# A change to a kernel

A Trainium2 kernel in raw Bass for eight cores. Each change is traced through the code before it is run; then its result is given, and at the end why.

## The inputs

From the reference program:

~~~python
kernel_name = 'mk_early_fusion_d1_tok_img256_r4_07d63d'
~~~

The reference program's inputs, by name, type and shape, before any split over the cores:

~~~text
x: float32 [8, 1, 1024, 64]
txt: float32 [8, 512, 64]
L0_tok_d_gamma_batched: float32 [1024, 1024]
L0_tok_Wq: float32 [64, 64]
L0_tok_bq: float32 [64]
L0_tok_Wk: float32 [64, 64]
L0_tok_bk: float32 [64]
L0_tok_Wv: float32 [64, 64]
L0_tok_bv: float32 [64]
L0_tok_Wo: float32 [64, 64]
L0_tok_bo: float32 [64]
L0_tok_prelu_a: float32 []
L0_attn_fw_norm: float32 [64]
L0_attn_fw_in_proj: float32 [256, 64]
L0_attn_fw_conv_w: float32 [128, 4]
L0_attn_fw_conv_b: float32 [128]
L0_attn_fw_x_proj: float32 [36, 128]
L0_attn_fw_dt_w: float32 [128, 4]
L0_attn_fw_dt_b: float32 [128]
L0_attn_fw_A_log: float32 [128, 16]
L0_attn_fw_D: float32 [128]
L0_attn_fw_out_proj: float32 [64, 128]
L0_attn_bw_norm: float32 [64]
L0_attn_bw_in_proj: float32 [256, 64]
L0_attn_bw_conv_w: float32 [128, 4]
L0_attn_bw_conv_b: float32 [128]
L0_attn_bw_x_proj: float32 [36, 128]
L0_attn_bw_dt_w: float32 [128, 4]
L0_attn_bw_dt_b: float32 [128]
L0_attn_bw_A_log: float32 [128, 16]
L0_attn_bw_D: float32 [128]
L0_attn_bw_out_proj: float32 [64, 128]
L0_ffn_attention_mask: float32 [8, 1, 1, 1024]
L0_ffn_wr: float32 [64, 1]
L0_ffn_br: float32 [1]
L0_ffn_w1: float32 [64, 256]
L0_ffn_b1: float32 [256]
L0_ffn_w2: float32 [256, 64]
L0_ffn_b2: float32 [64]
~~~

## The kernel

This version passes the check below. Parts that the changes do not touch are left out, as marked.

~~~python
from contextlib import ExitStack
import concourse.bass as bass
import concourse.mybir as mybir
from concourse.alu_op_type import AluOpType as ALU
F32 = mybir.dt.float32
BF16 = mybir.dt.bfloat16
ACT = mybir.ActivationFunctionType
AX_X = mybir.AxisListType.X
NCORES = 8
P = 128
DM = 64
TI, TX = 1024, 512
L = TI + TX
NT, NI = L // P, TI // P
DI = 128
NS = 16
RK = 4
CH = 512
NC = L // CH
TC = CH // P
HID = 4 * DM
KK = L // 2 - 1
EPS = 1e-5
TAPS = 4
UNITS = [(1, 2), (0, 0), (0, 1), (1, 1), (0, 2), (1, 0)]
# ... lines 26 to 32 stand in the diff
PACK_MIX = [("w_o2", DM), ("b_o", DM), ("slope", 1), ("ident", P)]
PACK_SSM = [("in_x", 2 * DI), ("conv_w", 2 * 2 * DI), ("norm", 2), ("in_z", 2 * DI), ("bc", 2 * 2 * NS),
            ("out_w", 2 * DM), ("a_log", 2 * TPC), ("conv_b", 2),
# ... lines 36 to 41 left out
def at_least(eng, sem, value):
    if value > 0:
        eng.wait_ge(sem, value)
def build(nc, T, out):
    with ExitStack() as ctx:
        def sb(name, shape, dt=F32):
            return ctx.enter_context(nc.sbuf_tensor(name, shape, dt))
        def sem(name):
            return ctx.enter_context(nc.semaphore(name))
        psum = ctx.enter_context(nc.psum_tensor("psum", [P, 8, 512], F32))
        bank = [psum[:, i, :] for i in range(8)]
        W = {}
# ... lines 54 to 60 left out
        ident = W["ident"]
# ... lines 62 to 64 left out
        a_neg = sb("a_neg", [P, 2 * TPC])
# ... lines 66 to 68 left out
        resid = sb("resid", [P, NT, DM])
# ... lines 70 to 79 left out
        xl_t = front[:, 4 * 2 * CH:4 * 2 * CH + L]
        gamma = sb("gamma", [P, 2, NI, CH])
        y_first = gamma[:, 0, :, :].rearrange("p (s i) t -> p s i t", i=2)
        v_all = sb("v_all", [P, NI, DM])
        r_t = sb("r_t", [P, 2, CH])
# ... lines 85 to 95 stand in the diff
        delta = sb("delta", [P, 2, CH])
        soft = sb("soft", [P, CH])
        u_drive = sb("u_drive", [P, 2, 2, CH])
# ... lines 99 to 111 left out
        hid, y_t = carve(gamma[:, :, :, :].rearrange("p h s t -> p (h s t)"), 2 * L, L // 2)
        w_row = x_pair[:, 0:L]
        hid = hid.rearrange("p (g t) -> p g t", g=2)
        higher = states[:, 0:NT * L // 2].bitcast(BF16).rearrange("p (j t) -> p j t", j=NT)
# ... lines 116 to 123 stand in the diff
        mix_in, ssm_in = sem("mixer_weights_in"), sem("ssm_weights_in")
        dt_in, ffn_in = sem("dt_weights_in"), sem("ffn_weights_in")
        x_in, txt_in = sem("x_in"), sem("text_in")
        gamma_in = [sem(f"gamma_in{i}") for i in range(8)]
        fills = sem("constants_filled")
        pool_fills, zeros_set = sem("pool_constants_filled"), sem("zeros_set")
# ... lines 130 to 136 stand in the diff
        sc_mm, sc_mixed, ret_mm = sem("scores_multiplied"), sem("scores_mixed"), sem("retained_added")
        ret_copied, y_mm = sem("retained_copied"), sem("mixer_out_multiplied")
        halves_done, prelu = sem("prelu_halves_done"), sem("prelu_done")
        s1_done = sem("summed_up")
# ... lines 141 to 147 stand in the diff
        raw_mm, rep_mm = sem("raw_delta_multiplied"), sem("bc_multiplied")
# ... lines 149 to 154 left out
        decay_done, drive_done = sem("decay_done"), sem("drive_done")
        u_in, u_driven = [[sem(f"{n}{i}") for i in range(2)] for n in ("u_spread", "pool_drive_done")]
        scanned, part_done, state_added = sem("scanned"), sem("c_product"), sem("state_added")
        skip_mm, gated, out_mm, added = sem("skip_multiplied"), sem("gated"), sem("out_multiplied"), sem("out_added")
# ... lines 159 to 165 stand in the diff
        hid_mm, hid_done = sem("hidden_multiplied"), sem("hidden_done")
        ffn_mm, y_t_done = sem("ffn_multiplied"), sem("ffn_out_copied")
# ... lines 168 to 171 left out
        def tiles(c):
            return slice(TC * c, TC * (c + 1))
        def cols(c):
            return slice(CH * c, CH * (c + 1))
# ... lines 176 to 178 left out
        def pair(u, j):
            return PAIRS * u + j
# ... lines 181 to 189 left out
        def own(J):
            return sum(not by_pool(k) for k in range(J))
# ... lines 192 to 200 left out
        def last_unit(c):
            return max(k for k in range(NU) if UNITS[k][1] == c)
        def chunk_ready(c):
            return NORM_ORDER.index(c) + 1
# ... lines 205 to 207 left out
        TURN_BANK = {2: 5, 0: 7, 1: 7}
        SCORE_BANK = [0, 2, 2, 4, 4, 4, 4, 4]
        FIRST_MIXED = 3
        MIXING = NI - FIRST_MIXED
# ... lines 212 to 219 stand in the diff
            done = LN_STEPS + IMAGE_LN_STEPS * (n - 1)
            return done + (max(i - 7, 0) if i < LN_STEPS else IMAGE_LN_STEPS)
        def n3_at(m, i):
            own_sums = m == len(FINAL_ORDER) - 1
# ... lines 224 to 230 stand in the diff
            for i in range(8):
# ... lines 232 to 237 left out
            sp.dma_start(packs["ffn"][:, :], T["pack_ffn"]).then_inc(ffn_in, 16)
# ... lines 239 to 250 left out
            for lo, up, ready, value in ((TC, NT, final, 8), (0, TC, out_ready, 1)):
                sp.wait_ge(ready, value)
                sp.dma_start(out[lo * P:up * P, :].rearrange("(t p) d -> p t d", p=P), y_out[:, lo:up, :])\
                    .then_inc(out_stored, 16)
            sp.wait_ge(out_stored, 32)
# ... lines 256 to 261 stand in the diff
            g_.memset(zeros[:, :], 0.0).then_inc(zeros_set, 1)
            def finish_delta(u):
                pool.wait_ge(slog_done, u + 1)
                pool.wait_ge(relu_done, u + 1)
                g_.tensor_tensor(delta[:, u % 2, :], delta[:, u % 2, :], soft[:, :], ALU.add).then_inc(delta_done, 1)
            def delta_x(u):
# ... lines 268 to 270 left out
                at_least(pool, du_mm, 2 * own(pair(u - 1, 0)))
# ... lines 272 to 277 stand in the diff
                pool.wait_ge(c_copied, u + 1)
                if J >= PAIRS:
# ... lines 280 to 285 left out
                    pool.wait_ge(s1_done, 2)
# ... lines 287 to 298 stand in the diff
                                 ALU.mult).then_inc(part_done, 1)
            def half_c_product(u, j):
                J, (d, _) = pair(u, j), UNITS[u]
                pool.wait_ge(scanned, 2 * J + 1)
                pool.wait_ge(state_added, 2 * (J - 3))
                g_.tensor_tensor(y_part(J)[:, 0, :], states_of(d, 2 * j), c_all[:, u % 2, :], ALU.mult).then_inc(part_done, 1)
            def drive_product(u, slot):
                pool.wait_ge(u_in[slot], 32 * (u + 1))
                pool.wait_ge(b_copied, u + 1)
# ... lines 308 to 313 stand in the diff
            for d in (1, 0):
                for k in range(2):
                    o = (2 * d + k) * NS
                    g_.tensor_copy(bc_w[:, d, k, :].rearrange("p (o n) -> p o n", o=8),
                                   W["bc"][:, o:o + NS].rearrange("p (o n) -> p o n", o=1).to_broadcast([P, 8, NS]))\
# ... lines 319 to 324 stand in the diff
                        half_c_product(u, j)
                    if u == 0 and j == 4:
                        g_.memset(xl_t[:, :], 1.0).then_inc(ones_row, 1)
# ... lines 328 to 332 left out
                        drive_product(u, 0)
# ... lines 334 to 340 stand in the diff
            g_.tensor_tensor(y_out[:, 0:TC, :], y_out[:, 0:TC, :], x_sum[:, 0:TC, :], ALU.add).then_inc(out_ready, 1)
        @block.scalar
        def _(act):
            a = nc.scalar
            act.dma_start(resid[:, NI:NT, :], T["txt"].rearrange("p (t d) -> p t d", d=DM)).then_inc(txt_in, 16)
# ... lines 346 to 352 stand in the diff
            def queries(i):
                act.wait_ge(q_mm, i + 1)
                a.activation(q_ext[:, cols(i)], bank[i][:, :], ACT.Copy).then_inc(q_copied, 1)
            def values():
                act.wait_ge(v_mm, 1)
                a.activation(v_all[:, :, :], bank[4][:, :].rearrange("p (s d) -> p s d", s=NI), ACT.Copy).then_inc(v_copied, 1)
            def retained(hh):
                act.wait_ge(ret_mm, NI * (hh + 1))
                a.activation(r_t[:, hh, :], Y_BANK[:, :], ACT.Copy).then_inc(ret_copied, 1)
            def sum_up(target, x, func, done, **kw):
                for t in range(TC):
                    last = a.activation(target[t], x[t], func, **{k: f[t] if k in ("bias", "accum_out") else f for k, f in kw.items()})
# ... lines 365 to 375 left out
            def mean_and_squares(c):
# ... lines 377 to 380 left out
                sum_up([x_sq[:, c, t, :] for t in range(TC)], tokens_of(resid, c), ACT.Square, var_done,
                       bias=each(stat[:, c, MEAN, :]), accum_out=each(stat[:, c, VAR, :]))
            def variance(c):
                act.wait_ge(var_done, c + 1)
                a.activation(stat[:, c, VE, :], stat[:, c, VAR, :], ACT.Copy, scale=1.0 / DM, bias=EPS)
                a.activation(stat[:, c, VE + 1, :], stat[:, c, VAR, :], ACT.Copy, scale=(1.0 + EPS) / DM, bias=EPS * EPS)\
                    .then_inc(ve_done, 1)
            def middle(c):
                sum_up([x_mid[:, c, t, :] for t in range(TC)], tokens_of(resid, c), ACT.Identity, middle_done,
                       bias=each(stat[:, c, MEAN, :]))
            def new_resid(c):
                n = chunk_ready(c) - 1
                act.wait_ge(ln, ln_at(n, LN_STEPS))
                act.wait_ge(middle_done, c + 1)
                for t in range(TC):
# ... lines 396 to 410 stand in the diff
                a.activation(x_pair[0:DM, 3 + CH * c:3 + CH * (c + 1)], bank[TURN_BANK[c]][0:DM, :], ACT.Copy)
                a.activation(x_pair[DM:P, 2 + CH * c:2 + CH * (c + 1)], bank[TURN_BANK[c]][DM:P, :], ACT.Copy).then_inc(xn_copied, 1)
            def silu_x(u, source):
                d, c = UNITS[u]
                act.wait_ge(conv_mm, u + 1)
                a.activation(xc[:, d, cols(c)], source[:, :], ACT.Silu, bias=W["conv_b"][:, d:d + 1]).then_inc(silu_done, 1)
# ... lines 417 to 447 left out
            def b_copy(u):
# ... lines 449 to 452 left out
                a.activation(b_all[:, u % 2, :], SIDE[:, :], ACT.Copy).then_inc(b_copied, 1)
            def c_copy(u):
                act.wait_ge(c_mm, u + 1)
                at_least(act, part_done, pair(u - 1, 0))
                a.activation(c_all[:, u % 2, :], SIDE[:, :], ACT.Copy).then_inc(c_copied, 1)
            def decays(J):
                u, j = divmod(J, PAIRS)
                d, _ = UNITS[u]
                for i in range(2):
# ... lines 462 to 477 stand in the diff
            nc.scalar.preload_act_table_set("natural_log_exp_and_others")
# ... lines 479 to 492 stand in the diff
                act.wait_ge(out_mm, u + 1)
                if u == NU - 1:
                    act.wait_ge(n3, n3_at(2, 3))
# ... lines 496 to 498 left out
                else:
                    a.activation(resid[:, tiles(c), :], o[:, 0:TC * DM].rearrange("p (t d) -> p t d", t=TC), ACT.Copy)\
                        .then_inc(added, 1)
            def mean_and_squares3(m):
                c = FINAL_ORDER[m]
                act.wait_ge(added, last_unit(c) + 1)
                a.activation(stat3[:, MEAN, tiles(c)], stat3[:, S1, tiles(c)], ACT.Copy, scale=-1.0 / DM).then_inc(mean3_done, 1)
# ... lines 506 to 511 stand in the diff
            def turned(m):
                c = FINAL_ORDER[m]
                act.wait_ge(turned3, m + 1)
                act.wait_ge(ones_row, 1)
                for odd in range(2):
                    a.activation(xl_t[0:DM, cols(c)].rearrange("p (t o q) -> p t o q", o=2, q=P)[:, :, odd, :],
                                 SIDE[DM * odd:DM * (odd + 1), 0:2 * P].rearrange("p (t q) -> p t q", q=P),
                                 ACT.Copy).then_inc(xt_copied, 1)
            def weight_row(m):
                act.wait_ge(row_mm, m + 1)
                a.activation(w_row[:, cols(FINAL_ORDER[m])], bank[ROW_BANK[m]][:, :], ACT.Copy).then_inc(row_copied, 1)
            c_copy(0)
            decays(1)
            retained(0)
# ... lines 526 to 534 stand in the diff
            normed(0)
# ... lines 536 to 544 left out
            mean_and_squares(1)
# ... lines 546 to 552 stand in the diff
            z_copy(1)
            for u in range(1, NU):
# ... lines 555 to 562 stand in the diff
                    if (u, j) == (NU - 2, 6):
# ... lines 564 to 571 stand in the diff
                        z_copy(2)
# ... lines 573 to 590 left out
                    if (u, j) == (NU - 1, 2):
                        mean_and_squares3(1)
# ... lines 593 to 602 stand in the diff
                    a.activation(hid[:, hg, cols(FINAL_ORDER[m])], bank[HID_BANKS[m][hg]][:, :], ACT.Gelu_apprx_tanh,
                                 bias=W["b_1"][:, hg:hg + 1]).then_inc(hid_done, 1)
            def ffn_out(m):
                c = FINAL_ORDER[m]
                act.wait_ge(ffn_mm, m + 1)
                for odd in range(2):
                    rows = slice(DM * odd, DM * (odd + 1))
                    last = a.activation(y_t[rows, c * 256:(c + 1) * 256].rearrange("p (t q) -> p t q", q=P),
# ... lines 611 to 626 stand in the diff
            t_ = nc.tensor
            def mm(o, lhsT, rhs, start=True, stop=True, **kw):
                return t_.matmul(o, lhsT, rhs, start=start, stop=stop, **kw)
# ... lines 630 to 651 left out
            def mixer_out(hh):
# ... lines 653 to 656 left out
                mm(o[:, 0:TC * DM], ident, W["b_o"].rearrange("p (o d) -> p o d", o=1).to_broadcast([P, TC, DM]), stop=False)
                for i in range(TC):
                    last = mm(o[:, i * DM:(i + 1) * DM], r_t[:, hh, i * P:(i + 1) * P], W["w_o2"], start=False, stop=i == TC - 1)
# ... lines 660 to 666 stand in the diff
                    pe.wait_ge(z_copied, 2)
                for q in range(TC):
                    last = t_.transpose(bank[TURN_BANK[c]][:, q * P:(q + 1) * P], x_rms[:, c, q, :, :].rearrange("p a d -> p (a d)"), ident)
                last.then_inc(xn_turned, 1)
            def conv_z(u):
# ... lines 672 to 674 left out
                if u == 0:
# ... lines 676 to 682 stand in the diff
                at_least(pe, added, u - 2)
                mm(SIDE[:, :], gate_w[:, d, :], x_pair[:, at:at + CH]).then_inc(z_mm, 1)
            def conv_x(u, target):
                d, c = UNITS[u]
                o = CH * c + (0 if d == 0 else 3)
                pe.wait_ge(xn_copied, needs(d, c))
# ... lines 689 to 695 stand in the diff
                    pe.wait_ge(z_copied, u + 1)
                mm(target[:, :], tap_w[:, d, 0, :], x_pair[:, o:o + CH], stop=False)
                mm(target[:, :], tap_w[:, d, 1, :], x_pair[:, o + 2:o + 2 + CH], start=False).then_inc(conv_mm, 1)
            def raw_delta(u):
# ... lines 700 to 703 left out
                mm(SIDE[:, :], delta_w[:, d, :], xc[:, d, cols(c)]).then_inc(raw_mm, 1)
            def b_rows(u):
                d, c = UNITS[u]
                pe.wait_ge(relu_done, u + 1)
                mm(SIDE[:, :], bc_w[:, d, 0, :], xc[:, d, cols(c)]).then_inc(rep_mm, 1)
            def c_rows(u):
                d, c = UNITS[u]
                pe.wait_ge(b_copied, u + 1)
                mm(SIDE[:, :], bc_w[:, d, 1, :], xc[:, d, cols(c)]).then_inc(c_mm, 1)
            def stood(u):
                _, c = UNITS[u]
# ... lines 715 to 721 stand in the diff
                    pe.wait_ge(resid_done, c + 1)
                at_least(pe, added, u)
                mm(o[:, 0:TC * DM], ident, resid[:, tiles(c), :], stop=False)
            def project(u):
# ... lines 726 to 738 left out
                for i in range(TC):
                    last = mm(o[:, i * DM:(i + 1) * DM], y_gate[:, i * P:(i + 1) * P], W["out_w"][:, d * DM:(d + 1) * DM],
# ... lines 741 to 768 left out
            def spread_du(J, i):
# ... lines 770 to 780 left out
                spread(bank[DU_BANK + i], J, i, du[:, u % 2, :], turn_of(u)).then_inc(du_mm, 1)
            def skip(u):
                d, c = UNITS[u]
# ... lines 784 to 790 stand in the diff
                kk, s = (2 * j + i) // NSTRIP, strip(J, i)
                pe.wait_ge(part_done, J + 1)
# ... lines 793 to 796 left out
            def prepare_delta():
                pe.wait_ge(dt_in, 16)
                for d in range(2):
                    last = mm(SIDE[:, d * DI:(d + 1) * DI], W["xp_dt"][0:RK, d * DI:(d + 1) * DI],
# ... lines 801 to 810 left out
            for s in range(NI):
                last = mm(bank[4][:, s * DM:(s + 1) * DM], x_t[:, s * P:(s + 1) * P], W["w_v"])
# ... lines 813 to 830 left out
            def turn3(m):
                c = FINAL_ORDER[m]
                pe.wait_ge(n3, n3_at(m, N3_STEPS))
                pe.wait_ge(added, (NU - 2, NU - 1, NU - 1)[m])
                at_least(pe, row_copied, min(m, 1) + (m == 1))
                at_least(pe, xt_copied, 2 * m)
                for q in range(2):
                    t = TC * c + 2 * q
# ... lines 839 to 845 stand in the diff
                    pe.wait_ge(added, NU - 1)
                if m == 2:
                    pe.wait_ge(gated, NU)
                for q in range(TC):
                    t = TC * FINAL_ORDER[m] + q
# ... lines 851 to 856 stand in the diff
                    spread_du(K, i)
# ... lines 858 to 901 left out
            for J in range(PAIRS, END):
# ... lines 903 to 949 left out
                if u == NU - 1:
# ... lines 951 to 954 left out
                    if 2 <= j < 6:
# ... lines 956 to 975 stand in the diff
                for hg in range(2):
                    last = mm(bank[HID_BANKS[m][0]][:, :], W["w_2"][:, hg * P:(hg + 1) * P], hid[:, hg, cols(c)],
                              start=hg == 0, stop=hg == 1)
                last.then_inc(ffn_mm, 1)
            def turn_out(m):
                pe.wait_ge(y_t_done, m + 1)
# ... lines 982 to 988 stand in the diff
                pe.wait_ge(compared, k + 1)
                for t in range(lo, up):
                    last = mm(bank[3][:, t:t + 1], higher[:, j, t * P:(t + 1) * P], ones_b[:, 0:1],
                              start=False, stop=k == len(PIECES) - 1, skip_group_check=True)
# ... lines 993 to 1007 stand in the diff
                ranks(k)
# ... lines 1009 to 1017 left out
        def _(dve):
# ... lines 1019 to 1026 left out
            def mix(p):
# ... lines 1028 to 1032 left out
                v.tensor_tensor(mixed[:, at, :], gamma[:, hh, s:s + 2, :], psum[:, b:b + 2, :], ALU.mult).then_inc(sc_mixed, 1)
            def prelu_and_sum(hh):
                dve.wait_ge(halves_done, hh + 1)
                dve.wait_ge(slope_set, 1)
                v.scalar_tensor_tensor(resid[:, tiles(hh), :], y_under[:, :, :], slope_neg[:, 0:1], y_over[:, :, :], ALU.mult, ALU.add)\
# ... lines 1038 to 1057 stand in the diff
                    lambda: v.tensor_reduce(st(S1), x, AX_X, ALU.add),
                    lambda: v.tensor_scalar(st(MEAN), st(S1), 1.0 / DM, None, ALU.mult),
                    lambda: v.tensor_tensor(xm, x, over(st(MEAN), DM), ALU.subtract),
                    lambda: v.tensor_tensor(xn, xm, xm, ALU.mult),
# ... lines 1062 to 1068 stand in the diff
                ]
                assert len(steps) == LN_STEPS
                for i, step in enumerate(steps):
                    at_least(dve, ln, ln_at(0, i))
# ... lines 1073 to 1100 stand in the diff
                u = J // PAIRS
                dve.wait_ge(b_copied, u + 1)
                dve.wait_ge(du_mm, 2 * own(J) + 2)
                if own_back(J, 3) is not None:
                    dve.wait_ge(scanned, 2 * own_back(J, 3) + 2)
                v.tensor_tensor(drive[:, own(J) % 3, :, :], psum[:, DU_BANK:DU_BANK + 2, :],
                                b_all[:, u % 2, :].rearrange("p (o t) -> p o t", o=1).to_broadcast([P, 2, CH]),
                                ALU.mult).then_inc(drive_done, 1)
# ... lines 1109 to 1152 left out
            def steps_of(norm_steps, n):
                for _ in range(n):
                    next(norm_steps)
            def taps(d):
                v.scalar_tensor_tensor(
# ... lines 1158 to 1160 left out
                    W["conv_w"][:, d * 2 * DI:(d + 1) * 2 * DI].rearrange("p (o c) -> p o c", o=2), ALU.mult, ALU.mult)\
                    .then_inc(prep_v, 1)
# ... lines 1163 to 1176 stand in the diff
                v.tensor_scalar(diag_w[:, d, :], ident, W["skip_d"][:, d:d + 1], None, ALU.mult).then_inc(prep_v, 1)
            steps_of(norm_2, 2)
# ... lines 1179 to 1186 stand in the diff
                own_sums = m == len(FINAL_ORDER) - 1
                def st(k):
                    return stat3[:, k, tiles(c)]
                todo = [
                    lambda: v.tensor_reduce(st(S1), x, AX_X, ALU.add),
                    lambda: v.tensor_scalar(st(MEAN), st(S1), 1.0 / DM, None, ALU.mult),
                    lambda: v.tensor_tensor(y, x, over(st(MEAN), DM), ALU.subtract),
                    lambda: v.tensor_tensor(sq, y, y, ALU.mult),
                    lambda: v.tensor_reduce(st(VAR), sq, AX_X, ALU.add),
# ... lines 1196 to 1225 stand in the diff
                    last = v.scalar_tensor_tensor(hi[:, j * P:(j + 1) * P], w_row[:, j * P:(j + 1) * P], w, W["before"],
                                                  ALU.is_le, ALU.mult, accum_out=row_sum[:, 0, j:j + 1])
                at = slice(max(lo, j + 1) * P, up * P)
                if at.start < at.stop:
                    slot = 1 if up == NT else 2
                    last = v.tensor_scalar(hi[:, at], w_row[:, at], w, 0.0, ALU.is_le, ALU.add,
                                           accum_out=row_sum[:, slot, j:j + 1])
                last.then_inc(compared, 1)
            def last_c_product():
# ... lines 1235 to 1237 left out
                dve.wait_ge(scanned, 2 * J + 2)
# ... lines 1239 to 1245 stand in the diff
                mix(FIRST_MIXED + J)
                if J == 2:
# ... lines 1248 to 1270 left out
            for J in range(PAIRS, END):
# ... lines 1272 to 1276 left out
                    image_norm(1)
# ... lines 1278 to 1296 stand in the diff
                return stat3[:, k, :]
            dve.wait_ge(compared, len(PIECES))
            q = st3(Q)
            v.tensor_tensor(q, row_sum[:, 0, :], W["threshold"], ALU.add).then_inc(final, 1)
            for i in (1, 2):
                dve.wait_ge(final, i)
                v.tensor_tensor(q, q, row_sum[:, i, :], ALU.add).then_inc(final, 1)
            dve.wait_ge(final, 3)
            dve.wait_ge(ranked, len(PIECES))
            v.tensor_tensor(q, bank[3][:, 0:NT], q, ALU.is_lt).then_inc(final, 1)
            dve.wait_ge(final, 4)
            v.tensor_tensor(q, q, st3(WT), ALU.mult).then_inc(final, 1)
# ... lines 1309 to 1315 stand in the diff
            v.tensor_tensor(y_out[:, TC:NT, :], y_out[:, TC:NT, :], x_sum[:, TC:NT, :], ALU.add).then_inc(final, 1)
# ... lines 1317 to 1323 left out
def layouts(I):
# ... lines 1325 to 1329 left out
    def both(n):
        return [np.asarray(I[f"L0_attn_{d}_{n}"]) for d in ("fw", "bw")]
# ... lines 1332 to 1389 left out
~~~

## The check

Each version is built for the chip and then run in the instruction-level simulator with its race detector on. The run must end, and the outputs must be finite and agree with the reference within bounds. A version can fail by a data race, a semaphore race, a deadlock, NaN or inf, wrong values, a read of memory that it has not written, or a refusal by the build. The simulator fills memory that was never written with NaN and refuses most reads of bytes that still belong to an earlier tile.

## Change 1, to the kernel above

~~~diff
--- before.py
+++ after.py
@@ -26,7 +26,7 @@
 NU = len(UNITS)
 NORM_ORDER = [2, 0, 1]
 FINAL_ORDER = [1, 2, 0]
-HID_BANKS = [(0, 1), (2, 4), (0, 1)]
+HID_BANKS = [(4, 5), (0, 1), (4, 2)]
 TPC, NSTRIP, PAIRS = 16, 4, 8
 FIRST_ROWS = 96
 PACK_FIRST = [("x_t", TI), ("w_qq", 2 * DM), ("w_kk", 2 * DM), ("w_v", DM)]
@@ -85,11 +85,12 @@
         y_over = sb("y_over", [P, TC, DM])
         y_under = sb("y_under", [P, TC, DM])
         slope_neg = sb("slope_neg", [P, 1])
+        minus_half = sb("minus_half", [P, 2, TC])
         x_mid = sb("x_mid", [P, NC, TC, DM])
         x_sq = sb("x_sq", [P, NC, TC, DM])
         x_rms = sb("x_rms", [P, NC, TC, 2, DM])
-        stat = sb("stat", [P, NC, 15, TC])
-        S1, MEAN, VAR, VE, LOG, R0, NW, RSTD, SLOPE, MIDDLE = 0, 1, 2, 3, 5, 7, 9, 11, 13, 14
+        stat = sb("stat", [P, NC, 9, TC])
+        S1, MEAN, VAR, VE, RSTD, SLOPE, MIDDLE = 0, 1, 2, 3, 5, 7, 8
         x_pair = sb("x_pair", [P, L + 8])
         xc = sb("xc", [P, 2, L])
         sz = sb("sz", [P, 2, L])
@@ -116,8 +117,8 @@
         xl, sq3 = (b[:, :, :, :].rearrange("p c t d -> p (c t) d") for b in (x_mid, x_sq))
         x_sum, y_out = (b.rearrange("p (t d) -> p t d", t=NT) for b in
                         carve(x_rms[:, :, :, :, :].rearrange("p c t a d -> p (c t a d)"), *[NT * DM] * 2))
-        stat3 = sb("stat3", [P, 12, NT])
-        WT, Q, DOT = 4, 6, 8
+        stat3 = sb("stat3", [P, 8, NT])
+        WT, Q, DOT = 4, 6, 7
         row_sum = sb("row_sum", [P, 3, NT])
         ones_b = sb("ones_b", [P, P], BF16)
         zero_b = sb("zero_b", [P, NT], BF16)
@@ -130,7 +131,7 @@
         prep_v, slope_set = sem("weights_scaled"), sem("slope_negated")
         prep_mm = sem("delta_weights_multiplied")
         prep_a = sem("weights_copied")
-        a_exp = sem("a_exponential")
+        a_exp, a_set = sem("a_exponential"), sem("a_negated")
         pick_done = sem("pick_filled")
         k_mm, k_copied, q_mm, q_copied = sem("k_multiplied"), sem("k_copied"), sem("q_multiplied"), sem("q_copied")
         v_mm, v_copied = sem("v_multiplied"), sem("v_copied")
@@ -141,7 +142,7 @@
         mean_done, var_done, ve_done = sem("mean_done"), sem("squares_summed"), sem("variance_done")
         middle_done, resid_done = sem("middle_subtracted"), sem("resid_done")
         ln = sem("norm_step")
-        ln_log, ln_exp = sem("norm_log"), sem("norm_exp")
+        rooted = sem("norm_roots_done")
         xn_turned, xn_copied = sem("normed_turned"), sem("normed_copied")
         z_mm, z_copied, z_done = sem("gate_multiplied"), sem("gate_copied"), sem("gate_silu_done")
         conv_mm, silu_done = sem("conv_multiplied"), sem("silu_done")
@@ -159,7 +160,7 @@
         ones_row = sem("row_of_ones")
         n3 = sem("norm3_step")
         mean3_done, var3_done, middle3_done = sem("norm3_mean_done"), sem("norm3_squares_summed"), sem("norm3_middle_subtracted")
-        n3_log, n3_exp = sem("norm3_log"), sem("norm3_exp")
+        ve3_done, rooted3 = sem("norm3_variance_done"), sem("norm3_roots_done")
         x_summed = sem("x_summed")
         turned3, xt_copied = sem("turned3"), sem("xl_turned_copied")
         row_mm, row_copied = sem("weight_row_multiplied"), sem("weight_row_copied")
@@ -212,8 +213,8 @@
         PIECES = [*((j, j, NT) for j in (TC, TC + 1)), *((j, TC, NT) for j in range(TC)),
                   *((j, j, NT) for j in range(TC + 2, NT)), *((j, j, TC) for j in range(TC))]
         ROW_BANK = [7, 7, 6]
-        LN_STEPS, N3_STEPS, SUMS = 14, 15, 5
-        IMAGE_LN_STEPS = 6
+        LN_STEPS, N3_STEPS, SUMS = 10, 11, 6
+        IMAGE_LN_STEPS = 2
         def ln_at(n, i):
             if n == 0:
                 return i
@@ -224,7 +225,7 @@
             return (N3_STEPS - SUMS) * m + (i if own_sums else max(i - SUMS, 0))
         NORM_AHEAD = {2: ln_at(1, LN_STEPS), 8: ln_at(2, LN_STEPS)}
         DL_BANK, DU_BANK, Y_BANK, SIDE = 0, 4, bank[6], bank[7]
-        LAST_OUT = bank[5]
+        LAST_OUT, Y_OUT = bank[2], (bank[5], bank[1])
         @block.sync
         def _(sp):
             sp.dma_start(front[0:FIRST_ROWS, 0:first_w], T["first"]).then_inc(x_in, 16)
@@ -256,6 +257,7 @@
         @block.gpsimd
         def _(pool):
             g_ = nc.gpsimd
+            g_.memset(minus_half[:, :, :], -0.5).then_inc(pool_fills, 1)
             g_.memset(x_pair[:, :], 0.0)
             g_.memset(zero_b[:, :], 0.0)
             g_.memset(ones_b[:, :], 1.0).then_inc(pool_fills, 1)
@@ -272,6 +274,20 @@
                 for slot in range(2):
                     at_least(pool, u_in[slot], 32 * (u - 1))
                 g_.tensor_tensor(du[:, u % 2, :], delta[:, u % 2, :], xc[:, d, cols(c)], ALU.mult).then_inc(du_done, 1)
+            def roots(n):
+                c = NORM_ORDER[n]
+                if n == 0:
+                    pool.wait_ge(ln, ln_at(0, 7))
+                else:
+                    pool.wait_ge(ve_done, n)
+                g_.tensor_tensor(stat[:, c, RSTD:RSTD + 2, :], stat[:, c, VE:VE + 2, :], minus_half[:, :, :], ALU.pow).then_inc(rooted, 1)
+            def roots3(m):
+                c = FINAL_ORDER[m]
+                if m < len(FINAL_ORDER) - 1:
+                    pool.wait_ge(ve3_done, m + 1)
+                else:
+                    pool.wait_ge(n3, n3_at(m, 6))
+                g_.tensor_tensor(stat3[:, RSTD, tiles(c)], stat3[:, VE, tiles(c)], minus_half[:, 0, :], ALU.pow).then_inc(rooted3, 1)
             def c_product(u, j):
                 J, (d, _) = pair(u, j), UNITS[u]
                 pool.wait_ge(scanned, 2 * J + 2)
@@ -287,12 +303,8 @@
                 if J in NORM_AHEAD:
                     pool.wait_ge(ln, NORM_AHEAD[J])
                 if u == NU - 2 and j == 7:
-                    pool.wait_ge(n3, n3_at(0, 8))
-                if u == NU - 1 and j == 0:
                     pool.wait_ge(n3, n3_at(0, N3_STEPS))
                 if u == NU - 1 and j == 4:
-                    pool.wait_ge(n3, n3_at(1, 8))
-                if u == NU - 1 and j == 5:
                     pool.wait_ge(n3, n3_at(1, N3_STEPS))
                 g_.tensor_tensor(y_part(J), states_of(d, 2 * j, 2),
                                  c_all[:, u % 2, :].rearrange("p (o t) -> p o t", o=1).to_broadcast([P, 2, CH]),
@@ -308,6 +320,8 @@
                 o = u_drive[:, slot, :, :]
                 g_.tensor_tensor(o, o, b_all[:, u % 2, :].rearrange("p (o t) -> p o t", o=1).to_broadcast([P, 2, CH]),
                                  ALU.mult).then_inc(u_driven[slot], 1)
+            pool.wait_ge(pool_fills, 1)
+            roots(0)
             pool.wait_ge(ssm_in, 16)
             g_.tensor_copy(pick[:, :, :], W["fold"].rearrange("p (m o) -> p m o", o=1).to_broadcast([P, 32, NS]))\
                 .then_inc(pick_done, 1)
@@ -319,6 +333,14 @@
                         .then_inc(pick_done, 1)
             for u in range(NU):
                 for j in range(PAIRS):
+                    if (u, j) == (0, 2):
+                        roots(1)
+                    if (u, j) == (0, 6):
+                        roots(2)
+                    if (u, j) == (NU - 2, 7):
+                        roots3(0)
+                    if (u, j) == (NU - 1, 4):
+                        roots3(1)
                     if pair(u, j) < NU * PAIRS - 1:
                         c_product(u, j)
                     else:
@@ -334,7 +356,10 @@
                     if j == (3 if u == 0 else 4) and len(pool_pairs(u)) > 1:
                         drive_product(u, 1)
             for m, c in enumerate(FINAL_ORDER):
+                if m == len(FINAL_ORDER) - 1:
+                    roots3(m)
                 pool.wait_ge(n3, n3_at(m, N3_STEPS))
+                pool.wait_ge(added, last_unit(c) + 1)
                 g_.tensor_tensor(x_sum[:, tiles(c), :], resid[:, tiles(c), :], xl[:, tiles(c), :], ALU.add).then_inc(x_summed, 1)
             pool.wait_ge(x_summed, NC)
             pool.wait_ge(final, 6)
@@ -346,7 +371,7 @@
             act.dma_start(packs["mix"][:, :], T["pack_mix"]).then_inc(mix_in, 16)
             act.dma_start(packs["dt"][0:RK, :], T["pack_dt"]).then_inc(dt_in, 16)
             act.dma_start(packs["ssm"][:, :], T["pack_ssm"]).then_inc(ssm_in, 16)
-            nc.scalar.preload_act_table_set("natural_log_exp_and_others")
+            nc.scalar.preload_act_table_set("silu_and_others")
             def keys():
                 act.wait_ge(k_mm, 1)
                 a.activation(k_ext[:, cols(0)], bank[2][:, :], ACT.Copy).then_inc(k_copied, 1)
@@ -396,15 +421,6 @@
                     last = a.activation(resid[:, TC * c + t, :], x_mid[:, c, t, :], ACT.Identity,
                                         scale=stat[:, c, SLOPE, t:t + 1], bias=stat[:, c, MIDDLE, t:t + 1])
                 last.then_inc(resid_done, 1)
-            def root(c):
-                n = chunk_ready(c) - 1
-                if n == 0:
-                    act.wait_ge(ln, ln_at(0, 7))
-                else:
-                    act.wait_ge(ve_done, c + 1)
-                a.activation(stat[:, c, LOG:LOG + 2, :], stat[:, c, VE:VE + 2, :], ACT.Ln).then_inc(ln_log, 1)
-                act.wait_ge(ln_log, n + 1)
-                a.activation(stat[:, c, R0:R0 + 2, :], stat[:, c, LOG:LOG + 2, :], ACT.Exp, scale=-0.5).then_inc(ln_exp, 1)
             def normed(c):
                 n = chunk_ready(c) - 1
                 act.wait_ge(xn_turned, n + 1)
@@ -462,16 +478,13 @@
                     act.wait_ge(dl_mm, 2 * J + i + 1)
                     o, n = bank[DL_BANK + 2 * (J % 2) + i], d * TPC + 2 * j + i
                     a.activation(o[:, :], o[:, :], ACT.Exp, scale=a_neg[:, n:n + 1]).then_inc(decay_done, 1)
-            act.wait_ge(pool_fills, 1)
+            act.wait_ge(pool_fills, 2)
             keys()
-            root(2)
             queries(0)
             queries(1)
+            normed(2)
             act.wait_ge(ssm_in, 16)
-            a.activation(a_neg[:, :], W["a_log"], ACT.Exp).then_inc(a_exp, 1)
-            normed(2)
             values()
-            nc.scalar.preload_act_table_set("silu_and_others")
             act.wait_ge(prep_mm, 1)
             a.activation(delta_w[:, :, :], SIDE[:, 0:2 * DI].rearrange("p (d c) -> p d c", d=2), ACT.Copy).then_inc(prep_a, 1)
             silu_x(0, Y_BANK)
@@ -479,14 +492,11 @@
             raw(0)
             softplus(0)
             b_copy(0)
-            act.wait_ge(prep_v, 3)
+            a.activation(a_neg[:, :], W["a_log"], ACT.Exp).then_inc(a_exp, 1)
+            act.wait_ge(a_exp, 1)
+            a.activation(a_neg[:, :], a_neg[:, :], ACT.Copy, scale=-1.0).then_inc(a_set, 1)
+            act.wait_ge(a_set, 1)
             decays(0)
-            def root3(m):
-                c = FINAL_ORDER[m]
-                act.wait_ge(n3, n3_at(m, 6))
-                a.activation(stat3[:, LOG, tiles(c)], stat3[:, VE, tiles(c)], ACT.Ln).then_inc(n3_log, 1)
-                act.wait_ge(n3_log, m + 1)
-                a.activation(stat3[:, R0, tiles(c)], stat3[:, LOG, tiles(c)], ACT.Exp, scale=-0.5).then_inc(n3_exp, 1)
             def copy_out(u):
                 _, c = UNITS[u]
                 o = SIDE if u < NU - 1 else LAST_OUT
@@ -506,6 +516,8 @@
                 act.wait_ge(mean3_done, m + 1)
                 sum_up(tokens_of(sq3, c), tokens_of(resid, c), ACT.Square, var3_done,
                        bias=each(stat3[:, MEAN, tiles(c)]), accum_out=each(stat3[:, VAR, tiles(c)]))
+                act.wait_ge(var3_done, m + 1)
+                a.activation(stat3[:, VE, tiles(c)], stat3[:, VAR, tiles(c)], ACT.Copy, scale=1.0 / DM, bias=EPS).then_inc(ve3_done, 1)
             def middle3(m):
                 c = FINAL_ORDER[m]
                 sum_up(tokens_of(xl, c), tokens_of(resid, c), ACT.Identity, middle3_done, bias=each(stat3[:, MEAN, tiles(c)]))
@@ -526,9 +538,8 @@
             decays(2)
             relus(0)
             mean_and_squares(0)
+            variance(0)
             decays(3)
-            variance(0)
-            root(0)
             middle(0)
             z_copy(0)
             decays(4)
@@ -546,7 +557,6 @@
             decays(8)
             c_copy(1)
             variance(1)
-            root(1)
             middle(1)
             decays(9)
             new_resid(0)
@@ -555,8 +565,6 @@
                 for j in range(PAIRS):
                     if (u, j) == (1, 1):
                         session(2)
-                    if (u, j) == (NU - 1, 5):
-                        root3(1)
                     if (u, j) == (NU - 2, 5):
                         copy_out(u - 1)
                         mean_and_squares3(0)
@@ -564,8 +572,6 @@
                         middle3(0)
                     if pair(u, j) + 2 < NU * PAIRS:
                         decays(pair(u, j) + 2)
-                    if (u, j) == (NU - 2, 7):
-                        root3(0)
                     if (u, j) == (1, 0):
                         normed(1)
                     if (u, j) == (1, 4):
@@ -593,10 +599,6 @@
                         middle3(1)
                     if u + 2 < NU and j == 6:
                         z_copy(u + 2)
-                    if u == NU - 1 and j == 6:
-                        weight_row(1)
-                    if u == NU - 1 and j == 7:
-                        turned(1)
             def hidden(m):
                 for hg in range(2):
                     act.wait_ge(hid_mm, 2 * m + hg + 1)
@@ -611,16 +613,18 @@
                                         bank[HID_BANKS[m][0]][rows, :].rearrange("p (t o q) -> p t o q", o=2, q=P)[:, :, odd, :],
                                         ACT.Identity, bias=W["b_2"][rows, 0:1])
                 last.then_inc(y_t_done, 1)
+            nc.scalar.preload_act_table_set("gelu_apprx_tanh_and_others")
+            weight_row(1)
+            act.wait_ge(part_done, pair(NU - 2, PAIRS - 1) + 1)
+            hidden(0)
+            turned(1)
+            hidden(1)
             copy_out(NU - 1)
-            root3(2)
-            nc.scalar.preload_act_table_set("gelu_apprx_tanh_and_others")
-            hidden(0)
+            ffn_out(0)
             weight_row(2)
             turned(2)
-            hidden(1)
-            ffn_out(0)
+            ffn_out(1)
             hidden(2)
-            ffn_out(1)
             ffn_out(2)
         @block.tensor
         def _(pe):
@@ -660,7 +664,7 @@
                 last.then_inc(y_mm, 1)
             def turn(c):
                 n = chunk_ready(c) - 1
-                pe.wait_ge(ln, ln_at(n, 12))
+                pe.wait_ge(ln, ln_at(n, 8))
                 if c == 0:
                     pe.wait_ge(z_copied, 1)
                 if c == 1:
@@ -676,7 +680,7 @@
                     pe.wait_ge(prep_v, 2)
                     pe.wait_ge(halves_done, 1)
                 if u == 1:
-                    pe.wait_ge(prep_v, 7)
+                    pe.wait_ge(prep_v, 6)
                     pe.wait_ge(c_copied, 2)
                 if u == 2:
                     pe.wait_ge(c_copied, 3)
@@ -689,7 +693,7 @@
                 if u == 0:
                     pe.wait_ge(prep_v, 1)
                 if u == 1:
-                    pe.wait_ge(prep_v, 7)
+                    pe.wait_ge(prep_v, 6)
                 if u == 2:
                     pe.wait_ge(z_copied, 2)
                 if u > 2:
@@ -715,7 +719,7 @@
                 if u < NU - 1:
                     o = SIDE
                 else:
-                    pe.wait_ge(drive_done, own(NU * PAIRS))
+                    pe.wait_ge(scanned, 2 * NU * PAIRS)
                     o = LAST_OUT
                 pe.wait_ge(ln, ln_at(0, LN_STEPS))
                 if c < TI // CH:
@@ -784,7 +788,7 @@
                 at_least(pe, gated, u)
                 if u == 0:
                     pe.wait_ge(halves_done, 2)
-                pe.wait_ge(prep_v, 7)
+                pe.wait_ge(prep_v, 6)
                 mm(Y_BANK[:, :], diag_w[:, d, :], xc[:, d, cols(c)], skip_group_check=True).then_inc(skip_mm, 1)
             def add_state(J, i):
                 u, j = divmod(J, PAIRS)
@@ -839,7 +843,7 @@
                     last = t_.transpose(SIDE[:, q * P:(q + 1) * P], xl[:, t:t + 2, :].rearrange("p t d -> p (t d)"), ident)
                 last.then_inc(turned3, 1)
             def weight_rows(m):
-                pe.wait_ge(n3, n3_at(m, 14))
+                pe.wait_ge(n3, n3_at(m, 10))
                 if m == 0:
                     pe.wait_ge(xt_copied, 2)
                 if m == 1:
@@ -851,6 +855,20 @@
                     last = mm(bank[ROW_BANK[m]][:, q * P:(q + 1) * P], stat3[:, WT, t:t + 1].to_broadcast([P, P]), ident)
                 last.then_inc(row_mm, 1)
             END = NU * PAIRS
+            def hidden(m):
+                pe.wait_ge(ffn_in, 16)
+                pe.wait_ge(ones_row, 1)
+                pe.wait_ge(xt_copied, 2 * m + 2)
+                if m == 0:
+                    pe.wait_ge(drive_done, own(END))
+                if m == 1:
+                    pe.wait_ge(scanned, 2 * (END - 1))
+                if m == 2:
+                    pe.wait_ge(y_t_done, 1)
+                    pe.wait_ge(added, NU)
+                for hg in range(2):
+                    mm(bank[HID_BANKS[m][hg]][:, :], W["w_1"][:, hg * P:(hg + 1) * P], xl_t[:, cols(FINAL_ORDER[m])])\
+                        .then_inc(hid_mm, 1)
             def spreads(J, K):
                 for i in range(2):
                     spread_delta(J, i)
@@ -956,20 +974,12 @@
                         keep_side()
                     if j == 6:
                         weight_rows(1)
+                        hidden(0)
                     if j == 7:
                         turn3(1)
             for k in (END - 2, END - 1):
                 for i in range(2):
                     add_state(k, i)
-            def hidden(m):
-                pe.wait_ge(ffn_in, 16)
-                pe.wait_ge(ones_row, 1)
-                pe.wait_ge(xt_copied, 2 * m + 2)
-                pe.wait_ge(scanned, 2 * END)
-                at_least(pe, y_t_done, m - 1)
-                for hg in range(2):
-                    mm(bank[HID_BANKS[m][hg]][:, :], W["w_1"][:, hg * P:(hg + 1) * P], xl_t[:, cols(FINAL_ORDER[m])])\
-                        .then_inc(hid_mm, 1)
             def ffn_out(m):
                 c = FINAL_ORDER[m]
                 pe.wait_ge(hid_done, 2 * m + 2)
@@ -982,7 +992,7 @@
                 pe.wait_ge(added, NU)
                 pe.wait_ge(hid_done, 4)
                 for t in range(TC * FINAL_ORDER[m], TC * (FINAL_ORDER[m] + 1), 2):
-                    last = t_.transpose(bank[4 + t // 8][:, t % 8 * DM:(t % 8 + 2) * DM], y_t[:, t * DM:(t + 2) * DM], ident)
+                    last = t_.transpose(Y_OUT[t // 8][:, t % 8 * DM:(t % 8 + 2) * DM], y_t[:, t * DM:(t + 2) * DM], ident)
                 last.then_inc(y_turned, 1)
             def ranks(k):
                 j, lo, up = PIECES[k]
@@ -993,15 +1003,14 @@
                 last.then_inc(ranked, 1)
             stood(NU - 1)
             project(NU - 1)
-            hidden(0)
             hidden(1)
-            pe.wait_ge(pool_fills, 1)
+            ffn_out(0)
+            pe.wait_ge(pool_fills, 2)
             mm(bank[3][:, 0:NT], ones_b[:, :], zero_b[:, :], stop=False, skip_group_check=True)
             ranks(0)
             ranks(1)
             weight_rows(2)
             turn3(2)
-            ffn_out(0)
             ffn_out(1)
             hidden(2)
             for k in range(2, 2 + TC):
@@ -1038,20 +1047,11 @@
                     .then_inc(prelu, 1)
                 dve.wait_ge(prelu, hh + 1)
                 v.tensor_reduce(stat[:, hh, S1, :], resid[:, tiles(hh), :], AX_X, ALU.add).then_inc(s1_done, 1)
-            def newton(st, r, x):
-                return [
-                    lambda: v.tensor_tensor(st(NW), st(R0), st(R0), ALU.mult),
-                    lambda: v.tensor_tensor(st(NW), st(NW), st(x), ALU.mult),
-                    lambda: v.tensor_scalar(st(NW), st(NW), -0.5, 1.5, ALU.mult, ALU.add),
-                    lambda: v.tensor_tensor(st(r), st(NW), st(R0), ALU.mult),
-                ]
             def norm(c):
                 n = chunk_ready(c) - 1
                 x, xm, xn = resid[:, tiles(c), :], x_mid[:, c, :, :], x_sq[:, c, :, :]
                 def st(k):
                     return stat[:, c, k, :]
-                def both(k):
-                    return stat[:, c, k:k + 2, :]
                 twice = xm.rearrange("p t (o d) -> p t o d", o=1).to_broadcast([P, TC, 2, DM])
                 factor = st(RSTD + 1).rearrange("p (t o q) -> p t o q", o=1, q=1).to_broadcast([P, TC, 2, DM])
                 steps = [
@@ -1062,7 +1062,6 @@
                     lambda: v.tensor_reduce(st(VAR), xn, AX_X, ALU.add),
                     lambda: v.tensor_scalar(st(VE), st(VAR), 1.0 / DM, EPS, ALU.mult, ALU.add),
                     lambda: v.tensor_scalar(st(VE + 1), st(VAR), (1.0 + EPS) / DM, EPS * EPS, ALU.mult, ALU.add),
-                    *newton(both, RSTD, VE),
                     lambda: v.tensor_tensor(x_rms[:, c, :, :, :], twice, factor, ALU.mult),
                     lambda: v.tensor_tensor(xn, xm, over(st(RSTD), DM), ALU.mult),
                     lambda: v.scalar_tensor_tensor(x, xn, 2.0, x, ALU.mult, ALU.add),
@@ -1073,28 +1072,23 @@
                     if i == 0:
                         dve.wait_ge(txt_in, 16)
                     if i == 7:
-                        dve.wait_ge(ln_exp, n + 1)
+                        dve.wait_ge(rooted, n + 1)
                     step().then_inc(ln, 1)
                     yield i
             def image_norm(c):
                 n = chunk_ready(c) - 1
                 def st(k):
                     return stat[:, c, k, :]
-                def both(k):
-                    return stat[:, c, k:k + 2, :]
                 twice = x_mid[:, c, :, :].rearrange("p t (o d) -> p t o d", o=1).to_broadcast([P, TC, 2, DM])
                 factor = st(RSTD + 1).rearrange("p (t o q) -> p t o q", o=1, q=1).to_broadcast([P, TC, 2, DM])
                 steps = [
-                    *newton(both, RSTD, VE),
                     lambda: v.tensor_tensor(x_rms[:, c, :, :, :], twice, factor, ALU.mult),
                     lambda: v.tensor_scalar(st(SLOPE), st(RSTD), 2.0, 1.0, ALU.mult, ALU.add),
                 ]
                 assert len(steps) == IMAGE_LN_STEPS
                 for i, step in enumerate(steps):
-                    at_least(dve, ln, ln_at(n, 7 + i) if i < IMAGE_LN_STEPS - 1 else ln_at(n, 12))
                     if i == 0:
-                        dve.wait_ge(ln_exp, n + 1)
-                    if i == 4:
+                        dve.wait_ge(rooted, n + 1)
                         dve.wait_ge(middle_done, c + 1)
                     step().then_inc(ln, 1)
             def products(J):
@@ -1163,14 +1157,12 @@
                 v.tensor_scalar(gate_w[:, d, :], W["in_z"][:, d * DI:(d + 1) * DI], W["norm"][:, d:d + 1], None,
                                 ALU.mult).then_inc(prep_v, 1)
             norm_2 = norm(2)
-            steps_of(norm_2, 12)
+            steps_of(norm_2, 8)
             keys()
             dve.wait_ge(ssm_in, 16)
             taps(1)
             mix(0)
             v.tensor_scalar(slope_neg[:, :], W["slope"], -1.0, None, ALU.mult).then_inc(slope_set, 1)
-            dve.wait_ge(a_exp, 1)
-            v.tensor_scalar(a_neg[:, :], a_neg[:, :], -1.0, None, ALU.mult).then_inc(prep_v, 1)
             mix(1)
             taps(0)
             for d in range(2):
@@ -1179,8 +1171,8 @@
             finish_delta(0)
             delta_x(0)
             mix(2)
-            dve.wait_ge(pool_fills, 1)
-            def norm3(m, steps):
+            dve.wait_ge(pool_fills, 2)
+            def norm3(m):
                 c = FINAL_ORDER[m]
                 y, sq = xl[:, tiles(c), :], sq3[:, tiles(c), :]
                 x = LAST_OUT[:, 0:TC * DM].rearrange("p (t d) -> p t d", t=TC)
@@ -1196,30 +1188,27 @@
                     lambda: v.tensor_scalar(st(VE), st(VAR), 1.0 / DM, EPS, ALU.mult, ALU.add),
                     lambda: v.tensor_tensor(sq, y, W["w_r"].rearrange("p (o d) -> p o d", o=1).to_broadcast([P, TC, DM]), ALU.mult),
                     lambda: v.tensor_reduce(st(DOT), sq, AX_X, ALU.add),
-                    *newton(st, RSTD, VE),
                     lambda: v.tensor_tensor(st(WT), st(DOT), st(RSTD), ALU.mult),
                     lambda: v.tensor_scalar(st(WT), st(WT), W["b_r"][:, 0:1], None, ALU.add),
                     lambda: v.tensor_tensor(y, y, over(st(RSTD), DM), ALU.mult),
                 ]
                 assert len(todo) == N3_STEPS
-                for i in steps:
+                for i in range(N3_STEPS):
                     if i < SUMS and not own_sums:
                         continue
                     at_least(dve, n3, n3_at(m, i))
                     if i == 0:
                         dve.wait_ge(out_mm, last_unit(c) + 1)
-                    if i == SUMS and not own_sums:
-                        dve.wait_ge(var3_done, m + 1)
                     if i == 6:
                         dve.wait_ge(ffn_in, 16)
                     if i == 6 and not own_sums:
                         dve.wait_ge(middle3_done, m + 1)
                     if i == 8:
-                        dve.wait_ge(n3_exp, m + 1)
+                        dve.wait_ge(rooted3, m + 1)
                     todo[i]().then_inc(n3, 1)
             def compare(k):
                 j, lo, up = PIECES[k]
-                dve.wait_ge(n3, n3_at(FINAL_ORDER.index(j // TC), 14))
+                dve.wait_ge(n3, n3_at(FINAL_ORDER.index(j // TC), 10))
                 dve.wait_ge(row_copied, 2 if up == NT else 3)
                 w, hi = stat3[:, WT, j:j + 1], higher[:, j, :]
                 if lo == j:
@@ -1239,7 +1228,6 @@
                 dve.wait_ge(c_copied, u + 1)
                 dve.wait_ge(state_added, 2 * (J - 3))
                 v.tensor_tensor(y_part(J)[:, 1, :], states_of(d, 2 * j + 1), c_all[:, u % 2, :], ALU.mult).then_inc(last_part, 1)
-            BEFORE_ROOT, AFTER_ROOT = range(8), range(8, N3_STEPS)
             END = NU * PAIRS
             def scans_and_mix(J):
                 scans(J, (0,))
@@ -1278,19 +1266,14 @@
                 if j == 1:
                     gate(u - 1)
                 if u == NU - 2 and j == 7:
-                    norm3(0, BEFORE_ROOT)
-                if u == NU - 1 and j == 0:
-                    norm3(0, AFTER_ROOT)
+                    norm3(0)
                 if u == NU - 1 and j == 4:
-                    norm3(1, BEFORE_ROOT)
-                if u == NU - 1 and j == 5:
-                    norm3(1, AFTER_ROOT)
+                    norm3(1)
             last_c_product()
             compare(0)
             gate(NU - 1)
             compare(1)
-            norm3(2, BEFORE_ROOT)
-            norm3(2, AFTER_ROOT)
+            norm3(2)
             for k in range(2, len(PIECES)):
                 compare(k)
             def st3(k):
@@ -1309,7 +1292,7 @@
             dve.wait_ge(final, 5)
             dve.wait_ge(y_turned, NC)
             for k, (lo, up) in enumerate(((0, 8), (8, NT))):
-                v.tensor_tensor(y_out[:, lo:up, :], bank[4 + k][:, 0:(up - lo) * DM].rearrange("p (t d) -> p t d", d=DM),
+                v.tensor_tensor(y_out[:, lo:up, :], Y_OUT[k][:, 0:(up - lo) * DM].rearrange("p (t d) -> p t d", d=DM),
                                 over(q[:, lo:up], DM), ALU.mult).then_inc(final, 1)
             dve.wait_ge(final, 7)
             dve.wait_ge(x_summed, NC)
~~~

### Trace

1. Hunks, in order.
- HID_BANKS becomes (4,5), (0,1), (4,2).
- `minus_half` is new; `stat` shrinks from 15 rows to 9, `stat3` from 12 to 8, both with new row numbers.
- `a_set`, `rooted`, `ve3_done` and `rooted3` replace the Ln/Exp semaphores.
- LN_STEPS is 10, N3_STEPS 11, SUMS 6, IMAGE_LN_STEPS 2. LAST_OUT moves to bank 2, Y_OUT to banks 5 and 1.
- Pool gains a memset, `roots` and `roots3`, and its `n3` waits change.
- Scalar loses `root` and `root3`, negates `a_neg` itself, and has a new tail order.
- PE gets new `prep_v`, `ln` and `n3` values, an earlier `hidden(0)`, and a new tail.
- Vector loses Newton, the `a_neg` step and the split of `norm3`.

2. Rows. `stat` uses S1 0, MEAN 1, VAR 2, VE 3-4, RSTD 5-6, SLOPE 7, MIDDLE 8, which is nine. `stat3` uses 0-3, WT 4, RSTD 5, Q 6, DOT 7, which is eight. Nothing overlaps, and SBUF use falls.

3. The new operand. `g_.tensor_tensor(... ALU.pow)` has SBUF fp32 inputs of equal shape, [P,2,4] or [P,4], so Pool touches no PSUM. VE is a variance plus a positive term, so the power is finite. `minus_half` is filled first and `pool.wait_ge(pool_fills, 1)` precedes `roots(0)`. Printed readers of the other fills now wait for 2. Both increments come from Pool in order.

4. Chunk 2's norm. Steps 0-6 end with VE+1, so `ln` is 7 and `roots(0)` waits for 7. Step 7 waits `rooted` 1. Total steps are 7+3=10, and 2+8 generator steps consume them all. `turn(2)` waits `ln` 8, just after the x_rms write. Does Pool's stop at `roots(0)` starve these steps? Steps 0-6 need only `txt_in` and themselves, and Pool's later products are not among their printed needs.

5. Image norms. ln_at(1,8)=11 is the x_rms step and ln_at(1,10)=12 is SLOPE; for n=2 these are 13 and 14. The two steps read RSTD+1 and RSTD, so they need no order between them. `rooted` n+1 and `middle_done` guard the inputs. `variance(0)` gives `ve_done` 1 and `variance(1)` gives 2, matching `ve_done, n`.

6. Can `roots(1)` at (0,2) deadlock? `c_product(0,2)` already waits `NORM_AHEAD[2]`, the end of chunk 0's norm, which needed the same variance. Drives come after `c_product` in a trip, so none is newly delayed ahead of that wait. This closes.

7. Can `roots(2)` at (0,6) deadlock? It needs `variance(1)`, which Scalar issues after `decays(8)` and `c_copy(1)`. `c_copy(1)` needs `part_done` 0. `decays(8)` needs delta of unit 1, from Vector's `finish_delta(1)`. `part_done` is 6 by then, enough for add_state up to J=5. The place where Vector calls `finish_delta(1)` is left out. This stays open, with no printed line showing a cycle.

8. `prep_v`. `taps` adds two (taps and gate_w): taps(1) reaches 2, taps(0) 4, diag_w 6. The removed `a_neg` was the old third, so 7 becomes 6. Unit 0 has d=1 and its waits of 1 and 2 still hold. `a_neg` goes Exp, wait `a_exp`, Copy with scale -1, wait `a_set`, then `decays(0)`. The `ssm_in` wait is earlier on Scalar.

9. `norm3` has 11 steps: six sums, then sq, DOT, WT, WT, y. For m=0 n3_at(0,10)=4 is the second WT and the end is 5; m=1 ends at 10; m=2 has VE at 16, WT at 20, y at 21. Is `sq3` overwritten under Scalar's Square, now that Vector's `var3_done` wait is gone? Scalar waits `var3_done` before writing VE, and middle3 comes later on Scalar. Step 6 waits `middle3_done`, so the Square is complete. Step 8 waits `rooted3`.

10. Roots of `norm3`. At (4,7) Pool runs `roots3(0)` after `ve3_done` 1, which follows `copy_out(3)` at trip (4,5). Only then does c_product wait `n3` 5, so Vector's step 8 can pass. At (5,4) the same holds with 2 and 10. In the tail Pool does x_sum for m=0 (`added` 4) and m=1 (`added` 5), then `roots3(2)` at `n3` 16, then x_sum at 21 and `added` 6. No wait precedes its own source.

11. Early `hidden(0)` at trip (5,6). Banks 4 and 5 are the DU banks; `drive_done` own(END) frees them. `xt_copied` 2 is turned(0). Scalar writes `hid` in gamma floats 512-1024 and 2048-2560, while Pool and PE still handle products of J 46-47. Is that `y_part`? Its definition is left out. `y_first` lies in gamma half 0; Scalar waits `part_done` 40, the end of unit 4, and `hid_mm` comes after unit 4's products were added on PE. Whether unit 5 uses another buffer is not printed. No overlap can be shown.

12. Row bank 7. `weight_rows(1)` is at j=6, then turn3(1) at j=7 waits `row_copied` 2. `weight_row(1)` is now after Scalar's loop, whose last decay is 47 in trip (5,5). It depends on `row_mm` 2 only, so PE proceeds.

13. Tail order. PE: stood, project, hidden(1), ffn_out(0), ranks, rows(2), turn3(2), ffn_out(1), hidden(2).
- Project needs gate(5), behind compare(0), which needs `row_copied` 2: already met.
- hidden(1) needs `xt_copied` 4, from turned(1) after Scalar's hidden(0).
- copy_out(5) waits `n3` 13 and out_mm 6; norm3(2) reaches 13 without it.
- hidden(2) needs `xt_copied` 6, `y_t_done` 1 and `added` 6, all earlier on Scalar; Scalar's own hidden(2) comes later. No cycle.

14. Tail banks. The Trainium skill's PSUM page makes any two engines in one bank and quadrant a collision, so each reuse needs a wait.
- Bank 2 for LAST_OUT: `scanned` 96. Vector's reads end by `n3` 13, which copy_out awaits.
- Banks 0 and 1: `scanned` 94 covers J=46, the last even pair.
- Bank 4: ffn_out(0) follows `hid_done` 2; hidden(2) follows `y_t_done` 1.
- Bank 2 again: `added` 6.
- Y_OUT banks 5 and 1: `hid_done` 4 covers Scalar's reads; Vector reads after `y_turned` 3.
- Bank 3 follows stood, hence `scanned` 96.

15. Weighing. Every printed count, row and bank closes. Two places rest on lines left out: Vector's `finish_delta(1)` against `roots(2)` (a hang) and `y_part` of unit 5 against `hid` (a race). The riskiest new access is Scalar's early Gelu write into `hid`; `act.wait_ge(part_done, pair(NU - 2, PAIRS - 1) + 1)` closes it as far as unit 4. The forecast is that the version passes.

Verdict before the run: it passes the check (chance of passing: 68 in 100).

### Result

The version passed the check. It also gave the right result on a Trainium2 chip.

## Why change 1 passed

A near version failed with a data race:

~~~text
RaceCondition: Single-core race (core 0)
READ(resid) without proper synchronization with prior op WRITE(resid) which is Activation instruction #247, but this READ is only synchronized with Activation instructions through #240.
Prior Instruction I-890 : ACT Activation wait:S[norm3_step]>=13 out=[dt.float32@resid_set:[[768, 128], [1, 256]]] in=[dt.float32@psum_set+1024:[[4096, 128], [1, 256]], 0, 1, 0] func=ActivationFunctionType.Copy  update:S[out_added]++1
[cut]
~~~

From that version to this one:

~~~diff
--- before.py
+++ after.py
@@ -360,4 +360,5 @@
                     roots3(m)
                 pool.wait_ge(n3, n3_at(m, N3_STEPS))
+                pool.wait_ge(added, last_unit(c) + 1)
                 g_.tensor_tensor(x_sum[:, tiles(c), :], resid[:, tiles(c), :], xl[:, tiles(c), :], ALU.add).then_inc(x_summed, 1)
             pool.wait_ge(x_summed, NC)
~~~

The fragile place is Pool's last `x_sum`, which adds `resid[:, tiles(c), :]` for c=0. `copy_out(NU-1)` writes those tiles on Scalar from `LAST_OUT`, waiting `n3_at(2, 3)` = 10 + 3 = 13.

The message names that writer: `norm3_step`>=13, psum offset 1024 (bank 2), 256 elements of `resid`, `out_added`++. Its READ is the Pool add: the near version lacks only the wait before it, and no other printed instruction behind that wait reads `resid`.

`n3_at(2, N3_STEPS)` = 21 does not cover the write. `norm3(2)` takes its own sums from bank 2, not `resid`, and its root comes from Pool through `rooted3`, so no step waits for Scalar's copy.

In the earlier passing kernel, `root3(2)` stood after `copy_out(NU - 1)` on Scalar, and `norm3` waited `n3_exp`. The Trainium skill's PSUM page calls Scalar's queue strict FIFO, so the end of `norm3(2)`, which was 35 there, then implied the copy. Moving the root to Pool cut that tie.

`pool.wait_ge(added, last_unit(c) + 1)` restores it: `last_unit(0)` is 5, so the wait is 6, which is `copy_out(5)`'s own increment. The deciding rule, from the code and the message, is that a reader needs a wait reaching its writer on another engine. The near version on a chip: not run.

The trace in hindsight. The forecast was right, but the trace missed the place that mattered most. Step 10 lists "`added` 6" only to rule out a hang; it does not say that without it the Pool read of `resid` is unordered. Step 15 calls the Gelu write into `hid` the riskiest access instead.

Recounted: `n3` 5, 10, 13, 16, 20, 21; `ln` 11 to 14; `prep_v` 6; `scanned` 94 and 96.

Steps 7 and 11 rested on left-out lines: where `finish_delta(1)` is called, and `y_part`. The simulator pass settles both for the checker: no hang, and no race reported on `hid`.

To carry over. When a computation moves from one engine to another, list what its old place in that engine's queue ordered, and check each later reader of earlier writes there, such as `x_sum` reading `resid`, for a wait that still reaches the writer.
